# Graph attention layer with normalised ReLU features, masked softmax and residual

A Trainium2 kernel in raw Bass, and a series of changes to it. Each change is traced through the code, then its result is given.

Each batch is normalised in T row tiles, rectified, and split into fp16 high and low parts; two dot products per row give the attention terms in `dots`. The counts of `d_row_ready` fix Q = 4 and T = 16, so a batch has 64 steps, each of which forms one block of scores, exponentiates it on scalar and multiplies it into `acc` and `acc_rest` on tensor. Adjacency rows become bf16 masks, and a gate built from each row's largest neighbour shifts the allowed scores and pushes the others far down. Sync issues the DMAs, gpsimd does the small per-row arithmetic, and vector does statistics, masks and scores and shares the final scaling with scalar. Every cross-engine order is a hand-written semaphore count, and the next batch's preparation is interleaved at fixed steps such as `NORM_STEP` and `ROWS_STEP`.

## The inputs

The reference program's inputs, by name, type and shape:

~~~text
x: float32 [8, 2048, 512]
adj: int32 [8, 2048, 2048]
L0_gnn_attn_w_src: float32 [512]
L0_gnn_attn_w_dst: float32 [512]
L0_gnn_attn_b: float32 [1]
~~~

## The kernel

This version passes the check below.

~~~python
from contextlib import ExitStack
import concourse.bass as bass
from concourse import mybir
F32 = mybir.dt.float32
F16 = mybir.dt.float16
BF16 = mybir.dt.bfloat16
I32 = mybir.dt.int32
ALU = mybir.AluOpType
ACT = mybir.ActivationFunctionType
AX = mybir.AxisListType
P = 128
SLOPE = 0.2
STEEP = 1.0 - SLOPE
EPS = 1e-5
P_SCALE = 4096.0
H_SCALE = 512.0
TINY = 2.0 ** -60
ROW_SCALE = 2.0 ** -65
LOWEST = -3.0e38
class Batch:
    def __init__(self, index, units, tiles, quarters, rows, slot, first=False, last=False):
        self.index, self.units, self.tiles, self.quarters, self.rows = index, units, tiles, quarters, rows
        self.slot = slot
        self.first = first
        self.last = last
def gnn_layer(nc, x, adj, w_src, w_dst, attn_b, out):
    B, N, H = x.shape
    T = N // P
    WIDE = 4
    Q = T // WIDE
    I = WIDE * P
    STEPS = Q * T
    MAIN = 460
    REST = H - MAIN
    HC = H + 2
    AHEAD = 2
    x_rows = x.rearrange("b n h -> (b n) h")
    adj_rows = adj.rearrange("b i j -> (b i) j")
    out_rows = out.rearrange("b n h -> (b n) h")
    row_scratch = nc.dram_tensor("row_scratch", [B, 2 * T * P], F32, kind="Internal").ap()
    HALVES = 2
    PER_QUARTER = 6
    NORM_STEP = [T * (t // PER_QUARTER) + 1 + 2 * (t % PER_QUARTER) for t in range(T)]
    SUM_STEP = [s + 3 if s % T < T - 5 else s + 5 for s in NORM_STEP]
    ROWS_STEP = SUM_STEP[-1] + 2
    D_MIN_STEP = (Q - 1) * T
    MASK_STEP = [[q * T + 3 * k for k in range(WIDE)] for q in range(Q)]
    TOP_STEP = [[[s + 1 + h for h in range(HALVES)] for s in MASK_STEP[q]] for q in range(Q)]
    MASK_STEP[Q - 1][0] = D_MIN_STEP - 2
    GATE_STEP = [TOP_STEP[q][WIDE - 1][HALVES - 1] for q in range(Q)]
    FIRST_MASK = [8, 10, 13, 15]
    FIRST_LOAD = [4, 6, 12, 14]
    nc.disable_value_cache = True
    with ExitStack() as ctx:
        def sb(name, shape, dt):
            return ctx.enter_context(nc.sbuf_tensor(name, shape, dt))
        def ps(name, shape, dt):
            return ctx.enter_context(nc.psum_tensor(name, shape, dt))
        def sem(name):
            return ctx.enter_context(nc.semaphore(name))
        adj_int = sb("adj_int", [P, 2, N], I32)
        mask = sb("mask", [P, 2, WIDE, N], BF16)
        gate_diag = sb("gate_diag", [P, 2, WIDE, P], BF16)
        h_hi = sb("h_hi", [P, 2, T, HC], F16)
        h_lo = sb("h_lo", [P, 2, T, HC], F16)
        x_norm = sb("x_norm", [P, 4, H], F32)
        x_res = sb("x_res", [P, WIDE, H], F32)
        out_sb = sb("out_sb", [P, WIDE, H], F32)
        h_full = sb("h_full", [P, 2, H], F32)
        prod = sb("prod", [P, 2, H], F32)
        prod_junk = sb("prod_junk", [P, 2, H], BF16)
        max_junk = sb("max_junk", [P, N], BF16)
        score = sb("score", [P, 2, I], F32)
        prob = sb("prob", [P, 2, I], F32)
        prob_hi = sb("prob_hi", [P, 4, I], F16)
        prob_lo = sb("prob_lo", [P, 4, I], F16)
        d_row = sb("d_row", [P, N], F32)
        s_row = sb("s_row", [P, 2, I], F32)
        w_src_b = sb("w_src_b", [P, H], F32)
        w_dst_b = sb("w_dst_b", [P, H], F32)
        bias_b = sb("bias_b", [P, 1], F32)
        bias_steep = sb("bias_steep", [P, 1], F32)
        ident_f = sb("ident_f", [P, P], F32)
        ident_b = sb("ident_b", [P, P], BF16)
        ones_f = sb("ones_f", [P, P], F32)
        d_diag = sb("d_diag", [P, 2, P], F32)
        ident_i = sb("ident_i", [P, P], I32)
        stats = sb("stats", [P, 2, 6], F32)
        mean_var = sb("mean_var", [P, 2, 2], F32)
        var_eps = sb("var_eps", [P, 1], F32)
        minus_half = sb("minus_half", [P, 1], F32)
        rstd = sb("rstd", [P, 2], F32)
        shift = sb("shift", [P, 2], F32)
        dots = sb("dots", [P, 2 * T], F32)
        d_steep = sb("d_steep", [P, T], F32)
        s_steep = sb("s_steep", [P, T], F32)
        exp_bias = sb("exp_bias", [P, T], F32)
        d_min = sb("d_min", [P, 1], F32)
        lift_raw = sb("lift_raw", [P, 1], F32)
        lift = sb("lift", [P, 1], F32)
        rows_sb = sb("rows_sb", [2 * T, P], F32)
        row_mul = sb("row_mul", [2 * T, 1], F32)
        row_add = sb("row_add", [2 * T, 1], F32)
        d_part = sb("d_part", [P, HALVES, WIDE], F32)
        d_top = sb("d_top", [P, WIDE], F32)
        d_max = sb("d_max", [P, WIDE], F32)
        w_low = sb("w_low", [P, WIDE], F32)
        w_high = sb("w_high", [P, WIDE], F32)
        w_sum = sb("w_sum", [P, WIDE], F32)
        w_pos = sb("w_pos", [P, WIDE], F32)
        w_max = sb("w_max", [P, WIDE], F32)
        gate = sb("gate", [P, WIDE], F32)
        rest_sb = sb("rest_sb", [P, WIDE, REST], F32)
        inv_sum = sb("inv_sum", [P, WIDE], F32)
        acc = ps("acc", [P, WIDE, 512], F32)
        acc_rest = ps("acc_rest", [P, 512], F32)
        gate_ps = [ps(f"gate_ps{i}", [P, 512], F32) for i in range(2)]
        rows_ps = ps("rows_ps", [P, 512], F32)
        weights_loaded = sem("weights_loaded")
        adj_loaded = [sem(f"adj_loaded{i}") for i in range(2)]
        x_norm_loaded = [sem(f"x_norm_loaded{i}") for i in range(4)]
        x_res_loaded = [sem(f"x_res_loaded{i}") for i in range(WIDE)]
        stored = [sem(f"stored{i}") for i in range(WIDE)]
        rows_written = sem("rows_written")
        d_row_ready = sem("d_row_ready")
        s_row_loaded = [sem(f"s_row_loaded{i}") for i in range(2)]
        const_step = sem("const_step")
        consts_ready = sem("consts_ready")
        bias_scaled = sem("bias_scaled")
        stats_raw = sem("stats_raw")
        stats_ready = sem("stats_ready")
        var_ready = sem("var_ready")
        rstd_ready = sem("rstd_ready")
        shift_ready = sem("shift_ready")
        h_full_ready = sem("h_full_ready")
        h_hi_ready = sem("h_hi_ready")
        h_lo_ready = sem("h_lo_ready")
        prod_ready = sem("prod_ready")
        dot_ready = sem("dot_ready")
        d_diag_ready = sem("d_diag_ready")
        d_spread = sem("d_spread")
        rows_turned = sem("rows_turned")
        rows_ready = sem("rows_ready")
        d_min_ready = sem("d_min_ready")
        lift_raw_ready = sem("lift_raw_ready")
        lift_ready = sem("lift_ready")
        s_steep_ready = sem("s_steep_ready")
        d_steep_ready = sem("d_steep_ready")
        exp_bias_ready = sem("exp_bias_ready")
        adj_fixed = sem("adj_fixed")
        mask_ready = sem("mask_ready")
        part_ready = sem("part_ready")
        d_top_ready = sem("d_top_ready")
        d_max_ready = sem("d_max_ready")
        w_parts_ready = sem("w_parts_ready")
        w_sum_ready = sem("w_sum_ready")
        w_pos_ready = sem("w_pos_ready")
        w_max_ready = sem("w_max_ready")
        gate_ready = sem("gate_ready")
        gate_diag_ready = sem("gate_diag_ready")
        mask_turned = sem("mask_turned")
        score_ready = sem("score_ready")
        prob_ready = sem("prob_ready")
        prob_hi_ready = sem("prob_hi_ready")
        prob_lo_ready = sem("prob_lo_ready")
        unit_done = sem("unit_done")
        acc_ready = sem("acc_ready")
        inv_ready = sem("inv_ready")
        acc_read = [sem(f"acc_read{w}") for w in range(WIDE)]
        rest_ready = sem("rest_ready")
        rest_read = sem("rest_read")
        rest_added = sem("rest_added")
        x_added = [sem(f"x_added{w}") for w in range(WIDE)]
        def known_below(n, limit):
            return isinstance(n, int) and n < limit
        def batch_at(n):
            return Batch(n, STEPS * n, T * n, Q * n, N * n, n % 2, n == 0, n == B - 1)
        def over_batches(eng, body):
            with eng.Fori(0, B // 2 - 1) as pair:
                held = [eng.snap(pair * (2 * c)) for c in (1, STEPS, T, Q, N)]
                b0, b1, b2 = (Batch(*(h + c * k for h, c in zip(held, (1, STEPS, T, Q, N))), k % 2)
                              for k in range(3))
                body(b0, b1)
                body(b1, b2)
            body(batch_at(B - 2), batch_at(B - 1))
            body(batch_at(B - 1), None)
        first = batch_at(0)
        block = ctx.enter_context(nc.Block())
        @block.sync
        def _(sp):
            def load_x_norm(b, i):
                if not (b.first and i < 4):
                    sp.wait_ge(h_full_ready, b.tiles + i - 3)
                sp.dma_start(x_norm[:, i % 4, :], x_rows[bass.ds(b.rows + P * i, P), :]) \
                    .then_inc(x_norm_loaded[i % 4], 16)
            def load_adj(b, i):
                if not (b.first and i < 2):
                    sp.wait_ge(mask_ready, b.tiles + i - 1)
                sp.dma_start(adj_int[:, i % 2, :], adj_rows[bass.ds(b.rows + P * i, P), :]) \
                    .then_inc(adj_loaded[i % 2], 16)
            def wait_result(g, w):
                if w % 2 == 0:
                    sp.wait_ge(acc_read[w], g + 2)
                else:
                    sp.wait_ge(x_added[w], g + 1)
                sp.wait_ge(rest_added, g + 2)
            def load_x_res(b, q):
                for w in range(WIDE):
                    if not (b.first and q == 0):
                        wait_result(b.quarters + q - 1, w)
                    sp.dma_start(x_res[:, w, :], x_rows[bass.ds(b.rows + I * q + P * w, P), :]) \
                        .then_inc(x_res_loaded[w], 16)
            def store(b, q):
                for w in range(WIDE):
                    wait_result(b.quarters + q, w)
                    sp.dma_start(out_rows[bass.ds(b.rows + I * q + P * w, P), :], out_sb[:, w, :]) \
                        .then_inc(stored[w], 16)
            def write_rows(nb):
                sp.wait_ge(rows_ready, nb.index + 1)
                sp.dma_start(row_scratch[bass.ds(nb.index, 1), :].rearrange("a (r p) -> (a r) p", p=P), rows_sb[:, :]) \
                    .then_inc(rows_written, 16)
            def load_d_row(nb):
                sp.wait_ge(d_top_ready, nb.quarters)
                sp.wait_ge(rows_written, 16 * (nb.index + 1))
                sp.dma_start(d_row[:, :], row_scratch[bass.ds(nb.index, 1), 0:N].partition_broadcast(P)) \
                    .then_inc(d_row_ready, 16)
            def load_s_row(b, q):
                if not (b.first and q == 0):
                    sp.wait_ge(score_ready, b.units + T * (q - 1) + 1)
                sp.wait_ge(rows_written, 16 * (b.index + 1))
                sp.dma_start(s_row[:, q % 2, :],
                             row_scratch[bass.ds(b.index, 1), N + I * q:N + I * (q + 1)].partition_broadcast(P)) \
                    .then_inc(s_row_loaded[q % 2], 16)
            for t in range(T):
                load_x_norm(first, t)
                if t == 1:
                    sp.dma_start(w_src_b[:, :], w_src.rearrange("(a h) -> a h", a=1).partition_broadcast(P)) \
                        .then_inc(weights_loaded, 16)
                    sp.dma_start(w_dst_b[:, :], w_dst.rearrange("(a h) -> a h", a=1).partition_broadcast(P)) \
                        .then_inc(weights_loaded, 16)
                    sp.dma_start(bias_b[:, :], attn_b.rearrange("(a h) -> a h", a=1).partition_broadcast(P)) \
                        .then_inc(weights_loaded, 16)
                for k in range(WIDE):
                    if t == FIRST_LOAD[k]:
                        load_adj(first, k)
            write_rows(first)
            load_s_row(first, 0)
            for i in range(T, T + 4):
                load_x_norm(first, i)
            for i in range(WIDE, WIDE + 2):
                load_adj(first, i)
            load_x_res(first, 0)
            def steps(b, after):
                for s in range(STEPS):
                    q = s // T
                    for p in range(Q):
                        for k in range(WIDE):
                            i = WIDE * (p + 1) + k + 2
                            if s == MASK_STEP[p][k] and (i < T or after):
                                load_adj(b, i)
                    if s % T == 1 and q > 0:
                        store(b, q - 1)
                        load_x_res(b, q)
                    for t in range(T):
                        if s == NORM_STEP[t] + 2 and after and (t + 4 < T or not after.last):
                            load_x_norm(after, t + 4)
                    if s == ROWS_STEP and after:
                        write_rows(after)
                        load_d_row(after)
                    if s == q * T + 10 and q < Q - 1:
                        load_s_row(b, q + 1)
                    if s == (Q - 1) * T + 10 and after:
                        load_s_row(after, 0)
                store(b, Q - 1)
                if after:
                    load_x_res(after, 0)
            over_batches(sp, steps)
            for w in range(WIDE):
                sp.wait_ge(stored[w], 16 * (B * Q + 1))
        @block.gpsimd
        def _(pool):
            nc.gpsimd.memset(ident_f[:, :], 0.0).then_inc(const_step, 1)
            nc.gpsimd.memset(minus_half[:, :], -0.5).then_inc(consts_ready, 1)
            nc.gpsimd.memset(row_mul[:, :], STEEP).then_inc(const_step, 1)
            pool.wait_ge(const_step, 2)
            nc.gpsimd.memset(row_mul[0:T, :], ROW_SCALE).then_inc(consts_ready, 1)
            nc.gpsimd.affine_select(out=ident_f[:, :], in_=ident_f[:, :], compare_op=ALU.not_equal, fill=1.0,
                                    base=0, pattern=[[-1, P]], channel_multiplier=1).then_inc(const_step, 1)
            pool.wait_ge(const_step, 3)
            nc.gpsimd.tensor_copy(ident_b[:, :], ident_f[:, :]).then_inc(consts_ready, 1)
            nc.gpsimd.tensor_copy(ident_i[:, :], ident_f[:, :]).then_inc(consts_ready, 1)
            nc.gpsimd.memset(h_hi[:, :, :, H:HC], H_SCALE).then_inc(consts_ready, 1)
            nc.gpsimd.memset(ones_f[:, :], 1.0).then_inc(consts_ready, 1)
            pool.wait_ge(bias_scaled, 1)
            nc.gpsimd.tensor_copy(row_add[:, :], bias_steep[0:2 * T, :]).then_inc(bias_scaled, 1)
            pool.wait_ge(bias_scaled, 2)
            nc.gpsimd.memset(row_add[0:T, :], 0.0).then_inc(consts_ready, 1)
            pool.wait_ge(consts_ready, 7)
            def norm_scalars(nb, t):
                n = nb.tiles + t
                pool.wait_ge(stats_ready, n + 1)
                pool.nop(nofuse=True)
                nc.gpsimd.tensor_scalar(var_eps[:, :], mean_var[:, t % 2, 1:2], EPS, H_SCALE ** -2,
                                        ALU.add, ALU.mult).then_inc(var_ready, 1)
                if not known_below(n, 2):
                    pool.wait_ge(h_full_ready, n - 1)
                pool.wait_ge(var_ready, n + 1)
                nc.gpsimd.tensor_tensor(rstd[:, t % 2:t % 2 + 1], var_eps[:, :], minus_half[:, :],
                                        ALU.pow).then_inc(rstd_ready, 1)
                pool.wait_ge(rstd_ready, n + 1)
                pool.nop(nofuse=True)
                nc.gpsimd.tensor_scalar(shift[:, t % 2:t % 2 + 1], mean_var[:, t % 2, 0:1], rstd[:, t % 2:t % 2 + 1],
                                        -1.0, ALU.mult, ALU.mult).then_inc(shift_ready, 1)
            def norm_products(nb, t):
                n = nb.tiles + t
                pool.wait_ge(h_full_ready, n + 1)
                for v, w in enumerate((w_dst_b, w_src_b)):
                    pool.wait_ge(dot_ready, 2 * n - 1 + v)
                    nc.gpsimd.tensor_tensor(prod[:, v, :], h_full[:, t % 2, :], w[:, :],
                                            ALU.mult).then_inc(prod_ready, 1)
            def norm_low(nb, t):
                pool.wait_ge(h_hi_ready, nb.tiles + t + 1)
                nc.gpsimd.tensor_tensor(h_lo[:, nb.slot, t, 0:H], h_full[:, t % 2, :], h_hi[:, nb.slot, t, 0:H],
                                        ALU.subtract).then_inc(h_lo_ready, 1)
            def batch_scalars(nb):
                pool.wait_ge(d_min_ready, nb.index + 1)
                pool.nop(nofuse=True)
                nc.gpsimd.tensor_scalar(lift_raw[:, :], d_min[:, :], -SLOPE / ROW_SCALE, 1.0,
                                        ALU.mult, ALU.add).then_inc(lift_raw_ready, 1)
                if not nb.first:
                    pool.wait_ge(gate_ready, nb.quarters)
                    pool.wait_ge(exp_bias_ready, nb.index)
                pool.wait_ge(lift_raw_ready, nb.index + 1)
                pool.nop(nofuse=True)
                nc.gpsimd.tensor_scalar(lift[:, :], lift_raw[:, :], 1.0, None, ALU.max).then_inc(lift_ready, 1)
                pool.wait_ge(dot_ready, 2 * nb.tiles + 2 * T)
                pool.nop(nofuse=True)
                nc.gpsimd.tensor_scalar(s_steep[:, :], dots[:, T:2 * T], STEEP, bias_steep[:, 0:1],
                                        ALU.mult, ALU.add).then_inc(s_steep_ready, 1)
            def fix_adj(nb, q, k):
                t = WIDE * q + k
                pool.wait_ge(adj_loaded[k % 2], 8 * nb.tiles + 16 * (t // 2 + 1))
                nc.gpsimd.tensor_tensor(adj_int[:, k % 2, t * P:(t + 1) * P], adj_int[:, k % 2, t * P:(t + 1) * P],
                                        ident_i[:, :], ALU.add).then_inc(adj_fixed, 1)
            def gates(nb, q):
                g = nb.quarters + q
                pool.wait_ge(d_top_ready, g + 1)
                pool.nop(nofuse=True)
                nc.gpsimd.tensor_scalar(d_max[:, :], d_top[:, :], TINY, 1.0 / ROW_SCALE,
                                        ALU.add, ALU.mult).then_inc(d_max_ready, 1)
                pool.wait_ge(d_max_ready, g + 1)
                pool.wait_ge(s_steep_ready, nb.index + 1)
                pool.nop(nofuse=True)
                nc.gpsimd.tensor_scalar(w_low[:, :], d_max[:, :], SLOPE, None, ALU.mult).then_inc(w_parts_ready, 1)
                nc.gpsimd.tensor_scalar(w_high[:, :], d_max[:, :], STEEP, None, ALU.mult).then_inc(w_parts_ready, 1)
                pool.wait_ge(w_parts_ready, 2 * (g + 1))
                nc.gpsimd.tensor_tensor(w_sum[:, :], w_high[:, :], s_steep[:, WIDE * q:WIDE * (q + 1)],
                                        ALU.add).then_inc(w_sum_ready, 1)
                pool.wait_ge(w_sum_ready, g + 1)
                pool.nop(nofuse=True)
                nc.gpsimd.tensor_scalar(w_pos[:, :], w_sum[:, :], 0.0, None, ALU.max).then_inc(w_pos_ready, 1)
                pool.wait_ge(w_pos_ready, g + 1)
                nc.gpsimd.tensor_tensor(w_max[:, :], w_low[:, :], w_pos[:, :], ALU.add).then_inc(w_max_ready, 1)
                pool.wait_ge(w_max_ready, g + 1)
                pool.wait_ge(lift_ready, nb.index + 1)
                pool.nop(nofuse=True)
                if not known_below(g, 1):
                    pool.wait_ge(gate_diag_ready, g)
                    pool.nop(nofuse=True)
                nc.gpsimd.tensor_scalar(gate[:, :], w_max[:, :], lift[:, 0:1], -1.0 / TINY,
                                        ALU.add, ALU.mult).then_inc(gate_ready, 1)
            def add_x(b, q, w):
                g = b.quarters + q
                pool.wait_ge(acc_read[w], g + 2)
                pool.wait_ge(x_res_loaded[w], 16 * g + 16)
                nc.gpsimd.tensor_tensor(out_sb[:, w, 0:MAIN], out_sb[:, w, 0:MAIN], x_res[:, w, 0:MAIN],
                                        ALU.add).then_inc(x_added[w], 1)
            for t in range(T + 1):
                if t < T:
                    norm_scalars(first, t)
                if t > 0:
                    norm_low(first, t - 1)
                for k in range(WIDE):
                    if t == FIRST_MASK[k] - 2:
                        fix_adj(first, 0, k)
            batch_scalars(first)
            gates(first, 0)
            def steps(b, after):
                for s in range(STEPS):
                    q = s // T
                    for p in range(Q):
                        nq, nb = (p + 1, b) if p < Q - 1 else (0, after)
                        if nb:
                            for k in range(WIDE):
                                if s == max(MASK_STEP[p][k] - 2, 0):
                                    fix_adj(nb, nq, k)
                            if s == GATE_STEP[p]:
                                gates(nb, nq)
                    if s % T == 0 and q > 0:
                        add_x(b, q - 1, 1)
                        add_x(b, q - 1, 3)
                    if after:
                        done = NORM_STEP.index(s - 2) if s - 2 in NORM_STEP else None
                        if done is not None:
                            norm_products(after, done)
                        if s in NORM_STEP:
                            norm_scalars(after, NORM_STEP.index(s))
                        if done is not None:
                            norm_low(after, done)
                        if s == D_MIN_STEP:
                            batch_scalars(after)
                add_x(b, Q - 1, 1)
                add_x(b, Q - 1, 3)
            over_batches(pool, steps)
        @block.scalar
        def _(act):
            def normalise(nb, t):
                n = nb.tiles + t
                act.wait_ge(x_norm_loaded[t % 4], 4 * nb.tiles + 16 * (t // 4 + 1))
                act.wait_ge(shift_ready, n + 1)
                if not known_below(n, 2):
                    act.wait_ge(h_lo_ready, n - 1)
                    if nb.first:
                        act.wait_ge(dot_ready, 2 * (n - 1))
                nc.scalar.activation(h_full[:, t % 2, :], x_norm[:, t % 4, :], ACT.Relu,
                                     bias=shift[:, t % 2:t % 2 + 1],
                                     scale=rstd[:, t % 2:t % 2 + 1]).then_inc(h_full_ready, 1)
                act.wait_ge(h_full_ready, n + 1)
                if not nb.first:
                    act.wait_ge(unit_done, nb.units - STEPS + 1)
                nc.scalar.activation(h_hi[:, nb.slot, t, 0:H], h_full[:, t % 2, :],
                                     ACT.Copy).then_inc(h_hi_ready, 1)
            def sum_products(nb, t):
                n = nb.tiles + t
                for v in range(2):
                    act.wait_ge(prod_ready, 2 * (n - T) + v + 1)
                    if t == 0 and v == 0 and not nb.first:
                        act.wait_ge(rows_turned, nb.index)
                        act.wait_ge(s_steep_ready, nb.index)
                        act.wait_ge(d_steep_ready, nb.index)
                        act.wait_ge(exp_bias_ready, nb.index)
                    nc.scalar.activation(prod_junk[:, v, :], prod[:, v, :], ACT.Copy, scale=1.0 / H_SCALE,
                                         accum_out=dots[:, v * T + t:v * T + t + 1]).then_inc(dot_ready, 1)
            def set_exp_bias(nb):
                if not nb.first:
                    act.wait_ge(prob_ready, nb.units)
                act.wait_ge(lift_ready, nb.index + 1)
                act.wait_ge(dot_ready, 2 * nb.tiles + 2 * T)
                nc.scalar.activation(exp_bias[:, :], dots[:, 0:T], ACT.Identity,
                                     bias=lift[:, 0:1]).then_inc(exp_bias_ready, 1)
            def probabilities(b, s):
                u = b.units + s
                j = s % T
                act.wait_ge(score_ready, u + 1)
                if s == 0:
                    act.wait_ge(exp_bias_ready, b.index + 1)
                nc.scalar.activation(prob[:, s % 2, :], score[:, s % 2, :], ACT.Exp,
                                     bias=exp_bias[:, j:j + 1]).then_inc(prob_ready, 1)
                act.wait_ge(prob_ready, u + 1)
                nc.scalar.activation(prob_hi[:, s % 4, :], prob[:, s % 2, :], ACT.Copy,
                                     scale=P_SCALE).then_inc(prob_hi_ready, 1)
            def scale_result(b, q, w):
                g = b.quarters + q
                act.wait_ge(inv_ready, g + 1)
                act.wait_ge(stored[w], 16 * g + 16)
                if w < WIDE - 1:
                    act.wait_ge(acc_ready, (WIDE - 1) * g + w + 1)
                else:
                    act.wait_ge(unit_done, b.units + T * (q + 1))
                nc.scalar.activation(out_sb[:, w, 0:MAIN], acc[:, w, 0:MAIN], ACT.Copy,
                                     scale=inv_sum[:, w:w + 1]).then_inc(acc_read[w], 1)
            def spread_diagonal(t):
                act.wait_ge(dot_ready, 2 * t + 1)
                if t > 1:
                    act.wait_ge(d_spread, t - 1)
                nc.scalar.activation(d_diag[:, t % 2, :], ident_f[:, :], ACT.Copy,
                                     scale=dots[:, t:t + 1]).then_inc(d_diag_ready, 1)
            def take_d_row(w):
                act.wait_ge(d_spread, WIDE * (w + 1))
                nc.scalar.activation(d_row[:, I * w:I * (w + 1)], acc[:, w, 0:I], ACT.Copy,
                                     scale=ROW_SCALE).then_inc(d_row_ready, 16 // WIDE)
            act.wait_ge(weights_loaded, 48)
            nc.scalar.activation(bias_steep[:, :], bias_b[:, :], ACT.Copy, scale=STEEP).then_inc(bias_scaled, 1)
            act.wait_ge(consts_ready, 7)
            for t in range(T + 3):
                if t < T:
                    normalise(first, t)
                if t > 2:
                    spread_diagonal(t - 3)
                    if (t - 3) % WIDE == WIDE - 1:
                        take_d_row((t - 3) // WIDE)
            set_exp_bias(first)
            for s in range(AHEAD):
                probabilities(first, s)
            def steps(b, after):
                for s in range(STEPS):
                    a = s + AHEAD
                    if a == STEPS and after:
                        set_exp_bias(after)
                    if s % T == T - 1:
                        scale_result(b, s // T, 1)
                    if a < STEPS or after:
                        probabilities(b if a < STEPS else after, a % STEPS)
                    if after:
                        for t in range(T):
                            if s == NORM_STEP[t] + 2:
                                normalise(after, t)
                            if s == SUM_STEP[t]:
                                sum_products(after, t)
                    if s % T == T - 1:
                        scale_result(b, s // T, 3)
            over_batches(act, steps)
        @block.vector
        def _(dve):
            def norm_stats(nb, t):
                n = nb.tiles + t
                dve.wait_ge(x_norm_loaded[t % 4], 4 * nb.tiles + 16 * (t // 4 + 1))
                nc.vector.bn_stats(stats[:, t % 2, :], x_norm[:, t % 4, :]).then_inc(stats_raw, 1)
            def norm_mean_var(nb, t):
                n = nb.tiles + t
                dve.wait_ge(stats_raw, n + 1)
                if not known_below(n, 2):
                    dve.wait_ge(shift_ready, n - 1)
                dve.nop(nofuse=True)
                nc.vector.bn_aggr(mean_var[:, t % 2, :], stats[:, t % 2, :]).then_inc(stats_ready, 1)
            def first_dots(t):
                dve.wait_ge(h_full_ready, t + 1)
                for v, w in enumerate((w_dst_b, w_src_b)):
                    if t > 0:
                        dve.wait_ge(dot_ready, 2 * t - 1 + v)
                    dve.nop(nofuse=True)
                    nc.vector.tensor_tensor_reduce(max_junk[:, v * H:(v + 1) * H], h_full[:, t % 2, :], w[:, :],
                                                   1.0 / H_SCALE, 0.0, ALU.mult, ALU.add,
                                                   dots[:, v * T + t:v * T + t + 1]).then_inc(dot_ready, 1)
            def take_rows(nb):
                dve.wait_ge(consts_ready, 7)
                dve.wait_ge(rows_turned, nb.index + 1)
                if not nb.first:
                    dve.wait_ge(rows_written, 16 * nb.index)
                nc.vector.tensor_scalar(rows_sb[:, :], rows_ps[0:2 * T, 0:P], row_mul[:, 0:1], row_add[:, 0:1],
                                        ALU.mult, ALU.add).then_inc(rows_ready, 1)
            def take_d_min(nb):
                dve.wait_ge(d_row_ready, 16 * (nb.index + 1))
                if not nb.first:
                    dve.wait_ge(lift_raw_ready, nb.index)
                nc.vector.tensor_reduce(d_min[:, :], d_row[:, :], AX.X, ALU.min).then_inc(d_min_ready, 1)
            def make_mask(nb, q, k):
                g = nb.quarters + q
                dve.wait_ge(adj_fixed, nb.tiles + WIDE * q + k + 1)
                if not known_below(g, 2):
                    dve.wait_ge(mask_turned, T * (g - 1) + 1)
                nc.vector.tensor_scalar(mask[:, q % 2, k, :], adj_int[:, k % 2, :], 0.0, TINY,
                                        ALU.is_equal, ALU.max).then_inc(mask_ready, 1)
            def search_mask(nb, q, k, h):
                n = nb.tiles + WIDE * q + k
                g = nb.quarters + q
                cols = slice(h * N // HALVES, (h + 1) * N // HALVES)
                if h == 0:
                    dve.wait_ge(mask_ready, n + 1)
                if known_below(n, WIDE):
                    dve.wait_ge(d_row_ready, 16 * (h + 1) // HALVES)
                elif h == 0:
                    dve.wait_ge(d_row_ready, 16 * (nb.index + 1))
                if known_below(n, WIDE):
                    dve.wait_ge(dot_ready, 2 * T)
                    if k + h:
                        dve.wait_ge(part_ready, WIDE * h + k)
                else:
                    dve.wait_ge(part_ready, HALVES * n)
                if k == 0 and not known_below(g, 1):
                    dve.wait_ge(d_top_ready, g)
                dve.nop(nofuse=True)
                nc.vector.tensor_tensor_reduce(max_junk[:, cols], d_row[:, cols], mask[:, q % 2, k, cols], 1.0,
                                               LOWEST, ALU.subtract, ALU.max,
                                               d_part[:, h, k:k + 1]).then_inc(part_ready, 1)
            def join_parts(nb, q):
                g = nb.quarters + q
                dve.wait_ge(part_ready, HALVES * WIDE * (g + 1))
                if not known_below(g, 1):
                    dve.wait_ge(d_max_ready, g)
                nc.vector.tensor_tensor(d_top[:, :], d_part[:, 0, :], d_part[:, 1, :],
                                        ALU.max).then_inc(d_top_ready, 1)
            def set_d_steep(nb):
                if not nb.first:
                    dve.wait_ge(score_ready, nb.units)
                dve.wait_ge(dot_ready, 2 * nb.tiles + 2 * T)
                nc.vector.tensor_scalar(d_steep[:, :], dots[:, 0:T], -STEEP, None,
                                        ALU.mult).then_inc(d_steep_ready, 1)
            def scores(b, s):
                u = b.units + s
                q, j = s // T, s % T
                if s == 0:
                    dve.wait_ge(d_steep_ready, b.index + 1)
                if j == 0:
                    dve.wait_ge(s_row_loaded[q % 2], 8 * b.quarters + 16 * (q // 2 + 1))
                dve.wait_ge(mask_turned, u + 1)
                nc.vector.scalar_tensor_tensor(score[:, s % 2, :], s_row[:, q % 2, :], d_steep[:, j:j + 1],
                                               gate_ps[s % 2][:, 0:I], ALU.max, ALU.add).then_inc(score_ready, 1)
            def low_halves(b, s):
                u = b.units + s
                dve.wait_ge(prob_hi_ready, u + 1)
                nc.vector.scalar_tensor_tensor(prob_lo[:, s % 4, :], prob[:, s % 2, :], P_SCALE,
                                               prob_hi[:, s % 4, :], ALU.mult,
                                               ALU.subtract).then_inc(prob_lo_ready, 1)
            def take_rest(b, q):
                g = b.quarters + q
                dve.wait_ge(rest_ready, g + 1)
                dve.wait_ge(rest_added, g + 1)
                for w in range(1, WIDE, 2):
                    dve.wait_ge(acc_read[w], g + 1)
                columns = acc_rest[:, 0:WIDE * (REST + 1)].rearrange("p (w c) -> p w c", w=WIDE)
                nc.vector.reciprocal(inv_sum[:, :], columns[:, :, REST]).then_inc(inv_ready, 1)
                nc.vector.tensor_copy(rest_sb[:, :, :], columns[:, :, 0:REST]).then_inc(rest_read, 1)
            def finish(b, q, w):
                g = b.quarters + q
                dve.wait_ge(acc_ready, (WIDE - 1) * g + w + 1)
                dve.wait_ge(inv_ready, g + 1)
                dve.wait_ge(x_res_loaded[w], 16 * g + 16)
                dve.wait_ge(stored[w], 16 * g + 16)
                nc.vector.scalar_tensor_tensor(out_sb[:, w, 0:MAIN], acc[:, w, 0:MAIN], inv_sum[:, w:w + 1],
                                               x_res[:, w, 0:MAIN], ALU.mult, ALU.add).then_inc(acc_read[w], 1)
            def finish_rest(b, q):
                g = b.quarters + q
                dve.wait_ge(rest_read, g + 2)
                for w in range(WIDE):
                    if w % 2:
                        dve.wait_ge(x_res_loaded[w], 16 * g + 16)
                        dve.wait_ge(stored[w], 16 * g + 16)
                    last = nc.vector.scalar_tensor_tensor(out_sb[:, w, MAIN:H], rest_sb[:, w, 0:REST],
                                                          inv_sum[:, w:w + 1], x_res[:, w, MAIN:H],
                                                          ALU.mult, ALU.add)
                last.then_inc(rest_added, 1)
            def diagonals(nb, q):
                g = nb.quarters + q
                dve.wait_ge(gate_ready, g + 1)
                if not known_below(g, 2):
                    dve.wait_ge(mask_turned, T * (g - 1) + 1)
                for k in range(WIDE):
                    last = nc.vector.tensor_scalar(gate_diag[:, q % 2, k, :], ident_b[:, :], gate[:, k:k + 1],
                                                   None, ALU.mult)
                last.then_inc(gate_diag_ready, 1)
            dve.sem_inc(rest_read, 1)
            dve.sem_inc(rest_added, 1)
            for w in range(WIDE):
                dve.sem_inc(acc_read[w], 1)
                dve.sem_inc(stored[w], 16)
            for t in range(T + 2):
                if t < T:
                    norm_stats(first, t)
                    norm_mean_var(first, t)
                if t == 0:
                    dve.wait_ge(weights_loaded, 48)
                if t > 1:
                    first_dots(t - 2)
                for k in range(WIDE):
                    if t == FIRST_MASK[k]:
                        make_mask(first, 0, k)
            for k in range(WIDE):
                search_mask(first, 0, k, 0)
                if k == 1:
                    take_rows(first)
                    set_d_steep(first)
            take_d_min(first)
            for k in range(WIDE):
                search_mask(first, 0, k, 1)
            join_parts(first, 0)
            diagonals(first, 0)
            scores(first, 0)
            scores(first, 1)
            low_halves(first, 0)
            def steps(b, after):
                for s in range(STEPS):
                    q = s // T
                    a = s + AHEAD
                    if a == STEPS and after:
                        set_d_steep(after)
                    if a < STEPS or after:
                        scores(b if a < STEPS else after, a % STEPS)
                    if s % T == T - 1:
                        take_rest(b, q)
                    if a - 1 < STEPS or after:
                        low_halves(b if a - 1 < STEPS else after, (a - 1) % STEPS)
                    if s % T == T - 1:
                        finish(b, q, 0)
                        finish(b, q, 2)
                    if s % T == 0 and q > 0:
                        finish_rest(b, q - 1)
                    if after:
                        for t in range(T):
                            if s == NORM_STEP[t]:
                                norm_stats(after, t)
                        if s == ROWS_STEP:
                            take_rows(after)
                        if s == D_MIN_STEP:
                            take_d_min(after)
                    for p in range(Q):
                        nq, nb = (p + 1, b) if p < Q - 1 else (0, after)
                        if nb:
                            for k in range(WIDE):
                                if s == MASK_STEP[p][k]:
                                    make_mask(nb, nq, k)
                                for h in range(HALVES):
                                    if s == TOP_STEP[p][k][h]:
                                        search_mask(nb, nq, k, h)
                            if s == GATE_STEP[p]:
                                join_parts(nb, nq)
                            if s == GATE_STEP[p] + 2:
                                diagonals(nb, nq)
                    if after:
                        for t in range(T):
                            if s == NORM_STEP[t]:
                                norm_mean_var(after, t)
                finish_rest(b, Q - 1)
            over_batches(dve, steps)
        @block.tensor
        def _(pe):
            def turn_rows(nb):
                pe.wait_ge(dot_ready, 2 * nb.tiles + 2 * T)
                if not nb.first:
                    pe.wait_ge(rows_ready, nb.index)
                nc.tensor.transpose(rows_ps[0:2 * T, 0:P], dots[:, :], ident_f[:, :]).then_inc(rows_turned, 1)
            def turn_masks(b, s):
                u = b.units + s
                q, j = s // T, s % T
                if j == 0:
                    pe.wait_ge(gate_diag_ready, b.quarters + q + 1)
                    pe.wait_ge(mask_ready, b.tiles + WIDE * (q + 1))
                for k in range(WIDE):
                    last = nc.tensor.matmul(gate_ps[s % 2][:, k * P:(k + 1) * P],
                                            mask[:, q % 2, k, j * P:(j + 1) * P], gate_diag[:, q % 2, k, :],
                                            start=True, stop=True)
                last.then_inc(mask_turned, 1)
            def multiply(b, s):
                u = b.units + s
                q, j = s // T, s % T
                if s == 0:
                    pe.wait_ge(h_lo_ready, b.tiles + T)
                hi = h_hi[:, b.slot, j, :]
                lo = h_lo[:, b.slot, j, :]
                start, stop = j == 0, j == T - 1
                if start:
                    pe.wait_ge(rest_read, b.quarters + q + 1)
                for w in range(WIDE):
                    p_hi = prob_hi[:, s % 4, w * P:(w + 1) * P]
                    p_lo = prob_lo[:, s % 4, w * P:(w + 1) * P]
                    c = w * (REST + 1)
                    rest = acc_rest[:, c:c + REST + 1]
                    nc.tensor.matmul(rest, p_hi, hi[:, MAIN:H + 1], start=start and w == 0, stop=False,
                                     skip_group_check=True)
                    nc.tensor.matmul(acc_rest[:, c:c + REST], p_hi, lo[:, MAIN:H], start=False, stop=False,
                                     skip_group_check=True)
                    last = nc.tensor.matmul(rest, p_lo, hi[:, MAIN:H + 1], start=False, stop=stop,
                                            skip_group_check=True)
                if stop:
                    last.then_inc(rest_ready, 1)
                for w in range(WIDE):
                    if start:
                        pe.wait_ge(acc_read[w], b.quarters + q + 1)
                    p_hi = prob_hi[:, s % 4, w * P:(w + 1) * P]
                    p_lo = prob_lo[:, s % 4, w * P:(w + 1) * P]
                    main = acc[:, w, 0:MAIN]
                    nc.tensor.matmul(main, p_hi, hi[:, 0:MAIN], start=start, stop=False)
                    nc.tensor.matmul(main, p_hi, lo[:, 0:MAIN], start=False, stop=False)
                    last = nc.tensor.matmul(main, p_lo, hi[:, 0:MAIN], start=False, stop=stop)
                    if stop and w < WIDE - 1:
                        last.then_inc(acc_ready, 1)
                last.then_inc(unit_done, 1)
            pe.wait_ge(consts_ready, 7)
            for t in range(T):
                pe.wait_ge(d_diag_ready, t + 1)
                nc.tensor.matmul(acc[:, t // WIDE, P * (t % WIDE):P * (t % WIDE + 1)], ones_f[:, :],
                                 d_diag[:, t % 2, :], start=True, stop=True).then_inc(d_spread, 1)
            turn_rows(first)
            turn_masks(first, 0)
            turn_masks(first, 1)
            def steps(b, after):
                for s in range(STEPS):
                    a = s + AHEAD
                    if s == ROWS_STEP and after:
                        turn_rows(after)
                    pe.wait_ge(prob_lo_ready, b.units + s + 1)
                    if a < STEPS or after:
                        turn_masks(b if a < STEPS else after, a % STEPS)
                    multiply(b, s)
            over_batches(pe, steps)
_INS = ["x", "adj", "L0_gnn_attn_w_src", "L0_gnn_attn_w_dst", "L0_gnn_attn_b"]
def kernel(**inputs):
    import numpy as _np
    import concourse.bacc as _bacc
    from concourse import mybir as _mybir
    from concourse.bass_utils import run_bass_kernel_spmd as _run
    nc = _bacc.Bacc("TRN2", target_bir_lowering=False, num_devices=1)
    arrays, args = {}, []
    for name in _INS:
        a = _np.ascontiguousarray(inputs[name])
        arrays[f"in_{name}_dram"] = a
        args.append(nc.dram_tensor(f"in_{name}_dram", a.shape, _mybir.dt.from_np(a.dtype), kind="ExternalInput").ap())
    x = arrays["in_x_dram"]
    args.append(nc.dram_tensor("out_0_dram", x.shape, _mybir.dt.from_np(x.dtype), kind="ExternalOutput").ap())
    gnn_layer(nc, *args)
    r = _run(nc, [arrays], core_ids=[0])
    return r.results[0]["out_0_dram"]
~~~

## The check

Each version is built for the chip and then run in the instruction-level simulator with its race detector on. The run must end, and the outputs must be finite and agree with the reference within bounds. A version can fail by a data race (a PSUM bank conflict among them), a semaphore race, a deadlock, NaN or inf, wrong values, a read of memory that it has not written, or a refusal by the build. The simulator fills memory that was never written with NaN and refuses most reads of bytes that still belong to an earlier tile.

## Change 1, to the kernel above

~~~diff
--- before.py
+++ after.py
@@ -231,19 +231,21 @@
                 sp.dma_start(s_row[:, q % 2, :],
                              row_scratch[bass.ds(b.index, 1), N + I * q:N + I * (q + 1)].partition_broadcast(P)) \
                     .then_inc(s_row_loaded[q % 2], 16)
+            sp.dma_start(w_src_b[:, :], w_src.rearrange("(a h) -> a h", a=1).partition_broadcast(P)) \
+                .then_inc(weights_loaded, 16)
+            sp.dma_start(w_dst_b[:, :], w_dst.rearrange("(a h) -> a h", a=1).partition_broadcast(P)) \
+                .then_inc(weights_loaded, 16)
+            sp.dma_start(bias_b[:, :], attn_b.rearrange("(a h) -> a h", a=1).partition_broadcast(P)) \
+                .then_inc(weights_loaded, 16)
             for t in range(T):
                 load_x_norm(first, t)
-                if t == 1:
-                    sp.dma_start(w_src_b[:, :], w_src.rearrange("(a h) -> a h", a=1).partition_broadcast(P)) \
-                        .then_inc(weights_loaded, 16)
-                    sp.dma_start(w_dst_b[:, :], w_dst.rearrange("(a h) -> a h", a=1).partition_broadcast(P)) \
-                        .then_inc(weights_loaded, 16)
-                    sp.dma_start(bias_b[:, :], attn_b.rearrange("(a h) -> a h", a=1).partition_broadcast(P)) \
-                        .then_inc(weights_loaded, 16)
-                for k in range(WIDE):
-                    if t == FIRST_LOAD[k]:
-                        load_adj(first, k)
+                if t == 4:
+                    load_adj(first, 0)
+                    load_adj(first, 1)
+            load_adj(first, 2)
+            load_adj(first, 3)
             write_rows(first)
+            load_d_row(first)
             load_s_row(first, 0)
             for i in range(T, T + 4):
                 load_x_norm(first, i)
@@ -290,7 +292,9 @@
             nc.gpsimd.tensor_copy(ident_b[:, :], ident_f[:, :]).then_inc(consts_ready, 1)
             nc.gpsimd.tensor_copy(ident_i[:, :], ident_f[:, :]).then_inc(consts_ready, 1)
             nc.gpsimd.memset(h_hi[:, :, :, H:HC], H_SCALE).then_inc(consts_ready, 1)
-            nc.gpsimd.memset(ones_f[:, :], 1.0).then_inc(consts_ready, 1)
+            pool.wait_ge(weights_loaded, 48)
+            pool.nop(nofuse=True)
+            nc.gpsimd.tensor_scalar(bias_steep[:, :], bias_b[:, :], STEEP, None, ALU.mult).then_inc(bias_scaled, 1)
             pool.wait_ge(bias_scaled, 1)
             nc.gpsimd.tensor_copy(row_add[:, :], bias_steep[0:2 * T, :]).then_inc(bias_scaled, 1)
             pool.wait_ge(bias_scaled, 2)
@@ -557,20 +561,22 @@
                 cols = slice(h * N // HALVES, (h + 1) * N // HALVES)
                 if h == 0:
                     dve.wait_ge(mask_ready, n + 1)
+                junk = h
                 if known_below(n, WIDE):
+                    junk = k % HALVES
                     dve.wait_ge(d_row_ready, 16 * (h + 1) // HALVES)
-                elif h == 0:
-                    dve.wait_ge(d_row_ready, 16 * (nb.index + 1))
-                if known_below(n, WIDE):
                     dve.wait_ge(dot_ready, 2 * T)
-                    if k + h:
-                        dve.wait_ge(part_ready, WIDE * h + k)
+                    if k > 1 or h:
+                        dve.wait_ge(part_ready, WIDE * h + k - 1)
                 else:
-                    dve.wait_ge(part_ready, HALVES * n)
-                if k == 0 and not known_below(g, 1):
-                    dve.wait_ge(d_top_ready, g)
+                    if h == 0:
+                        dve.wait_ge(d_row_ready, 16 * (nb.index + 1))
+                    dve.wait_ge(part_ready, HALVES * n + h - 1)
+                    if k == 0:
+                        dve.wait_ge(d_top_ready, g)
                 dve.nop(nofuse=True)
-                nc.vector.tensor_tensor_reduce(max_junk[:, cols], d_row[:, cols], mask[:, q % 2, k, cols], 1.0,
+                nc.vector.tensor_tensor_reduce(max_junk[:, junk * N // HALVES:(junk + 1) * N // HALVES],
+                                               d_row[:, cols], mask[:, q % 2, k, cols], 1.0,
                                                LOWEST, ALU.subtract, ALU.max,
                                                d_part[:, h, k:k + 1]).then_inc(part_ready, 1)
             def join_parts(nb, q):
@@ -647,11 +653,12 @@
             for t in range(T + 2):
                 if t < T:
                     norm_stats(first, t)
-                    norm_mean_var(first, t)
-                if t == 0:
+                if t == 2:
                     dve.wait_ge(weights_loaded, 48)
                 if t > 1:
                     first_dots(t - 2)
+                if t < T:
+                    norm_mean_var(first, t)
                 for k in range(WIDE):
                     if t == FIRST_MASK[k]:
                         make_mask(first, 0, k)
~~~

The change moves the weight loads and `norm_mean_var`, puts a `bias_steep` computation on gpsimd in place of the `ones_f` memset, adds `load_d_row(first)`, and alternates halves of `max_junk` in `search_mask`. Two things are to be checked: whether `consts_ready` reaches every count waited for, with `ones_f` written before its matmuls, and whether `d_row` and `d_row_ready` receive exactly the writes and increments their readers assume.

`consts_ready` gets 1 each from `minus_half`, `row_mul[0:T, :]`, `ident_b`, `ident_i`, `h_hi` and `row_add[0:T, :]`. That is six, against waits for 7 on gpsimd, scalar, vector and tensor, so the kernel must stall, with `ones_f` unwritten. `d_row_ready` would get 4 from each of four `take_d_row` calls and 16 more from `load_d_row(first)`, 32 where 16 is assumed. Both writers of `d_row` lie behind the unmet 7, so that surplus is never reached.

Ahead of those waits gpsimd now runs `nc.gpsimd.tensor_scalar(bias_steep[:, :], bias_b[:, :], STEEP, None, ALU.mult)`. The scalar block still opens with `nc.scalar.activation(bias_steep[:, :], bias_b[:, :], ACT.Copy, scale=STEEP)`. The only wait on another engine's work ahead of either is `weights_loaded` at 48, supplied by the three DMAs at the head of the sync queue.

Neither engine waits for the other, so `bias_steep` has two unordered writers. Both store STEEP times the bias, so this clash alone would not harm a chip. The race detector meets it once the weights land, before the stall leaves every engine parked.

Verdict: it fails with a data race.

Result: the version failed with a data race.

~~~text
RaceCondition: Single-core race (core 0)
WRITE(bias_steep) without proper synchronization with prior op WRITE(bias_steep) which is Activation instruction #1, but this WRITE is only synchronized with Activation instructions through #0.
Prior Instruction I-6325 : ACT Activation wait:S[weights_loaded]>=48 out=[dt.float32@bias_steep_set:[[1, 128], [1, 1]]] in=[dt.float32@bias_b_set:[[1, 128], [1, 1]], 0, 0.8, 0] func=ActivationFunctionType.Copy  update:S[bias_scaled]++1
Current Instruction I-2779 :  PL TensorScalarPtr out=[dt.float32@bias_steep_set:[[1, 128], [1, 1]]] in=[dt.float32@bias_b_set:[[1, 128], [1, 1]], 0.8] op0=AluOpType.mult reverse0=False op1=AluOpType.bypass reverse1=False apply_transpose=False is_tensor_scalar_addr=False is_scalar_tensor_tensor=False is_tensor_tensor_scan=False negate_second_output=False  update:S[bias_scaled]++1
~~~

## Change 2, to the kernel above

~~~diff
--- before.py
+++ after.py
@@ -557,20 +557,22 @@
                 cols = slice(h * N // HALVES, (h + 1) * N // HALVES)
                 if h == 0:
                     dve.wait_ge(mask_ready, n + 1)
+                junk = h
                 if known_below(n, WIDE):
+                    junk = k % HALVES
                     dve.wait_ge(d_row_ready, 16 * (h + 1) // HALVES)
-                elif h == 0:
-                    dve.wait_ge(d_row_ready, 16 * (nb.index + 1))
-                if known_below(n, WIDE):
                     dve.wait_ge(dot_ready, 2 * T)
-                    if k + h:
-                        dve.wait_ge(part_ready, WIDE * h + k)
+                    if k > 1 or h:
+                        dve.wait_ge(part_ready, WIDE * h + k - 1)
                 else:
-                    dve.wait_ge(part_ready, HALVES * n)
-                if k == 0 and not known_below(g, 1):
-                    dve.wait_ge(d_top_ready, g)
+                    if h == 0:
+                        dve.wait_ge(d_row_ready, 16 * (nb.index + 1))
+                    dve.wait_ge(part_ready, HALVES * n + h - 1)
+                    if k == 0:
+                        dve.wait_ge(d_top_ready, g)
                 dve.nop(nofuse=True)
-                nc.vector.tensor_tensor_reduce(max_junk[:, cols], d_row[:, cols], mask[:, q % 2, k, cols], 1.0,
+                nc.vector.tensor_tensor_reduce(max_junk[:, junk * N // HALVES:(junk + 1) * N // HALVES],
+                                               d_row[:, cols], mask[:, q % 2, k, cols], 1.0,
                                                LOWEST, ALU.subtract, ALU.max,
                                                d_part[:, h, k:k + 1]).then_inc(part_ready, 1)
             def join_parts(nb, q):
@@ -647,11 +649,12 @@
             for t in range(T + 2):
                 if t < T:
                     norm_stats(first, t)
-                    norm_mean_var(first, t)
-                if t == 0:
+                if t == 2:
                     dve.wait_ge(weights_loaded, 48)
                 if t > 1:
                     first_dots(t - 2)
+                if t < T:
+                    norm_mean_var(first, t)
                 for k in range(WIDE):
                     if t == FIRST_MASK[k]:
                         make_mask(first, 0, k)
~~~

The change lets consecutive `search_mask` calls write alternating halves of `max_junk` with a `part_ready` wait one count lower, and moves `norm_mean_var` behind `first_dots` in the first batch. Two things are to be checked: whether each half of `max_junk` is rewritten only after its previous writer has finished, and whether `first_dots(t - 2)` can complete without the `norm_mean_var` call that now follows it.

In the prologue, number the `search_mask` calls i = WIDE * h + k, 0 to 7. Call i writes half `k % HALVES`, which is i % 2, so that half's previous writer is call i - 2. From i = 2 the wait is `part_ready` at i - 1, the increments of calls 0 to i - 2, since VectorE's queue is strict FIFO (the Trainium skill, PSUM page). Calls 0 and 1 wait for `dot_ready` at 2 * T, past every `first_dots` write. Later, call 2 * n + h writes half h and waits for 2 * n + h - 1. At the seam, n = 4 with h = 0 waits for 7, which covers call 6, the last on half 0.

`first_dots(t - 2)` waits for `h_full_ready` at t - 1. `normalise(first, t - 2)` needs `shift_ready` at t - 1, fed by `norm_mean_var(first, t - 2)` two iterations back. It also needs `dot_ready` at 2 * (t - 3) and `h_lo_ready` at t - 3, both from tile t - 4. Tile t's statistics are not asked for. The `weights_loaded` wait still precedes `first_dots(0)`.

Verdict: it passes the check.

Result: the version passed the check.

## Change 3, on top of change 2

~~~diff
--- before.py
+++ after.py
@@ -43,10 +43,10 @@
     NORM_STEP = [T * (t // PER_QUARTER) + 1 + 2 * (t % PER_QUARTER) for t in range(T)]
     SUM_STEP = [s + 3 if s % T < T - 5 else s + 5 for s in NORM_STEP]
     ROWS_STEP = SUM_STEP[-1] + 2
-    D_MIN_STEP = (Q - 1) * T
+    D_MIN_STEP = ROWS_STEP + 2
     MASK_STEP = [[q * T + 3 * k for k in range(WIDE)] for q in range(Q)]
     TOP_STEP = [[[s + 1 + h for h in range(HALVES)] for s in MASK_STEP[q]] for q in range(Q)]
-    MASK_STEP[Q - 1][0] = D_MIN_STEP - 2
+    MASK_STEP[Q - 1][0] = (Q - 1) * T - 2
     GATE_STEP = [TOP_STEP[q][WIDE - 1][HALVES - 1] for q in range(Q)]
     FIRST_MASK = [8, 10, 13, 15]
     FIRST_LOAD = [4, 6, 12, 14]
@@ -95,6 +95,8 @@
         d_steep = sb("d_steep", [P, T], F32)
         s_steep = sb("s_steep", [P, T], F32)
         exp_bias = sb("exp_bias", [P, T], F32)
+        d_low = sb("d_low", [P, 1], F32)
+        d_low_diag = sb("d_low_diag", [P, P], F32)
         d_min = sb("d_min", [P, 1], F32)
         lift_raw = sb("lift_raw", [P, 1], F32)
         lift = sb("lift", [P, 1], F32)
@@ -141,6 +143,9 @@
         d_spread = sem("d_spread")
         rows_turned = sem("rows_turned")
         rows_ready = sem("rows_ready")
+        d_low_ready = sem("d_low_ready")
+        d_low_diag_ready = sem("d_low_diag_ready")
+        d_low_spread = sem("d_low_spread")
         d_min_ready = sem("d_min_ready")
         lift_raw_ready = sem("lift_raw_ready")
         lift_ready = sem("lift_ready")
@@ -322,10 +327,17 @@
                 pool.wait_ge(h_hi_ready, nb.tiles + t + 1)
                 nc.gpsimd.tensor_tensor(h_lo[:, nb.slot, t, 0:H], h_full[:, t % 2, :], h_hi[:, nb.slot, t, 0:H],
                                         ALU.subtract).then_inc(h_lo_ready, 1)
+            def d_low_diagonal(nb):
+                pool.wait_ge(d_low_ready, nb.index + 1)
+                if not nb.first:
+                    pool.wait_ge(d_low_spread, nb.index)
+                pool.nop(nofuse=True)
+                nc.gpsimd.tensor_scalar(d_low_diag[:, :], ident_f[:, :], d_low[:, 0:1], None,
+                                        ALU.mult).then_inc(d_low_diag_ready, 1)
             def batch_scalars(nb):
                 pool.wait_ge(d_min_ready, nb.index + 1)
                 pool.nop(nofuse=True)
-                nc.gpsimd.tensor_scalar(lift_raw[:, :], d_min[:, :], -SLOPE / ROW_SCALE, 1.0,
+                nc.gpsimd.tensor_scalar(lift_raw[:, :], d_min[:, :], -SLOPE, 1.0,
                                         ALU.mult, ALU.add).then_inc(lift_raw_ready, 1)
                 if not nb.first:
                     pool.wait_ge(gate_ready, nb.quarters)
@@ -383,6 +395,7 @@
                 for k in range(WIDE):
                     if t == FIRST_MASK[k] - 2:
                         fix_adj(first, 0, k)
+            d_low_diagonal(first)
             batch_scalars(first)
             gates(first, 0)
             def steps(b, after):
@@ -407,6 +420,8 @@
                             norm_scalars(after, NORM_STEP.index(s))
                         if done is not None:
                             norm_low(after, done)
+                        if s == ROWS_STEP:
+                            d_low_diagonal(after)
                         if s == D_MIN_STEP:
                             batch_scalars(after)
                 add_x(b, Q - 1, 1)
@@ -539,11 +554,16 @@
                     dve.wait_ge(rows_written, 16 * nb.index)
                 nc.vector.tensor_scalar(rows_sb[:, :], rows_ps[0:2 * T, 0:P], row_mul[:, 0:1], row_add[:, 0:1],
                                         ALU.mult, ALU.add).then_inc(rows_ready, 1)
+            def take_d_low(nb):
+                dve.wait_ge(dot_ready, 2 * nb.tiles + 2 * T)
+                if not nb.first:
+                    dve.wait_ge(d_low_diag_ready, nb.index)
+                nc.vector.tensor_reduce(d_low[:, :], dots[:, 0:T], AX.X, ALU.min).then_inc(d_low_ready, 1)
             def take_d_min(nb):
-                dve.wait_ge(d_row_ready, 16 * (nb.index + 1))
+                dve.wait_ge(d_low_spread, nb.index + 1)
                 if not nb.first:
                     dve.wait_ge(lift_raw_ready, nb.index)
-                nc.vector.tensor_reduce(d_min[:, :], d_row[:, :], AX.X, ALU.min).then_inc(d_min_ready, 1)
+                nc.vector.tensor_reduce(d_min[:, :], rows_ps[:, P:2 * P], AX.X, ALU.min).then_inc(d_min_ready, 1)
             def make_mask(nb, q, k):
                 g = nb.quarters + q
                 dve.wait_ge(adj_fixed, nb.tiles + WIDE * q + k + 1)
@@ -660,6 +680,8 @@
                         make_mask(first, 0, k)
             for k in range(WIDE):
                 search_mask(first, 0, k, 0)
+                if k == 0:
+                    take_d_low(first)
                 if k == 1:
                     take_rows(first)
                     set_d_steep(first)
@@ -694,6 +716,7 @@
                                 norm_stats(after, t)
                         if s == ROWS_STEP:
                             take_rows(after)
+                            take_d_low(after)
                         if s == D_MIN_STEP:
                             take_d_min(after)
                     for p in range(Q):
@@ -720,8 +743,13 @@
             def turn_rows(nb):
                 pe.wait_ge(dot_ready, 2 * nb.tiles + 2 * T)
                 if not nb.first:
-                    pe.wait_ge(rows_ready, nb.index)
+                    pe.wait_ge(d_min_ready, nb.index)
                 nc.tensor.transpose(rows_ps[0:2 * T, 0:P], dots[:, :], ident_f[:, :]).then_inc(rows_turned, 1)
+            def spread_d_low(nb):
+                pe.wait_ge(d_low_diag_ready, nb.index + 1)
+                pe.wait_ge(rows_ready, nb.index + 1)
+                nc.tensor.matmul(rows_ps[:, P:2 * P], ones_f[:, :], d_low_diag[:, :],
+                                 start=True, stop=True).then_inc(d_low_spread, 1)
             def turn_masks(b, s):
                 u = b.units + s
                 q, j = s // T, s % T
@@ -774,6 +802,7 @@
                 nc.tensor.matmul(acc[:, t // WIDE, P * (t % WIDE):P * (t % WIDE + 1)], ones_f[:, :],
                                  d_diag[:, t % 2, :], start=True, stop=True).then_inc(d_spread, 1)
             turn_rows(first)
+            spread_d_low(first)
             turn_masks(first, 0)
             turn_masks(first, 1)
             def steps(b, after):
@@ -781,6 +810,8 @@
                     a = s + AHEAD
                     if s == ROWS_STEP and after:
                         turn_rows(after)
+                    if s == D_MIN_STEP and after:
+                        spread_d_low(after)
                     pe.wait_ge(prob_lo_ready, b.units + s + 1)
                     if a < STEPS or after:
                         turn_masks(b if a < STEPS else after, a % STEPS)
~~~

The change derives `d_min` from `dots` through `d_low`, a diagonal and a ones matmul into `rows_ps`, instead of reducing `d_row`, and moves `D_MIN_STEP` to two steps after `ROWS_STEP`. Two things are to be checked: whether PE writes and vector reads of the `rows_ps` bank never overlap, and whether the waits among `take_d_low`, `d_low_diagonal`, `spread_d_low` and `take_d_min` form no cycle.

`rows_ps` is `[P, 512]` fp32, 2 KiB per partition, one bank. Each batch touches it four times. `turn_rows` writes; `take_rows` reads after `rows_turned`; `spread_d_low` writes after `pe.wait_ge(rows_ready, nb.index + 1)`; `take_d_min` reads after `dve.wait_ge(d_low_spread, nb.index + 1)`. The next batch's `turn_rows` waits for `d_min_ready` at its own index, raised by that last read. Each access waits for the one before, so tensor and vector alternate.

`take_d_low` needs `dot_ready`, `d_low_diagonal` needs `d_low_ready`, and `spread_d_low` needs `d_low_diag_ready` and `rows_ready`. Vector issues `take_d_low` and `take_rows` ahead of `take_d_min`, in the prologue and in `steps`. There the first two stand at step 44 and `take_d_min` at 46, with `spread_d_low` at the head of tensor's step 46. `batch_scalars` also wants `gate_ready`, whose last `gates` call stands at step 43. Reuse waits at `nb.index` ask only for the previous batch, so no circle closes.

`dots` is safe too: `sum_products` waits for `s_steep_ready`, which gpsimd raises behind `d_min_ready`.

Verdict: it passes the check.

Result: the version passed the check.

## Change 4, on top of change 3

~~~diff
--- before.py
+++ after.py
@@ -747,7 +747,8 @@
                 nc.tensor.transpose(rows_ps[0:2 * T, 0:P], dots[:, :], ident_f[:, :]).then_inc(rows_turned, 1)
             def spread_d_low(nb):
                 pe.wait_ge(d_low_diag_ready, nb.index + 1)
-                pe.wait_ge(rows_ready, nb.index + 1)
+                if not nb.first:
+                    pe.wait_ge(d_min_ready, nb.index)
                 nc.tensor.matmul(rows_ps[:, P:2 * P], ones_f[:, :], d_low_diag[:, :],
                                  start=True, stop=True).then_inc(d_low_spread, 1)
             def turn_masks(b, s):
~~~

The change replaces the `rows_ready` wait in `spread_d_low` with a wait on the previous batch's `d_min_ready`, which the first batch skips. Two things are to be checked: whether the matmul into `rows_ps[:, P:2 * P]` is ordered after `take_rows` has read that bank in every batch, and whether `take_d_min` has finished reading those columns before the next batch's matmul rewrites them.

In the first batch vector issues `search_mask` for k = 0, then `take_d_low(first)`, then `search_mask` for k = 1, and only then `take_rows(first)`. `d_low_ready` lets gpsimd run `d_low_diagonal(first)`, which raises `d_low_diag_ready` to 1. With `nb.first` set, that is now the only semaphore `spread_d_low(first)` waits for after the transpose. So the matmul into `rows_ps[:, P:2 * P]` is ordered after `take_d_low` and not after `take_rows`. `take_rows` in turn waits for `rows_turned` at 1, the transpose alone, so nothing orders the two.

They share a bank: `rows_ps` is 512 fp32 per partition. The matmul writes all 128 partitions and `take_rows` reads the first 2 * T = 32. By the Trainium skill's PSUM page, a TensorE write and a VectorE read on one bank and quadrant at once collide even at disjoint columns, so a chip can be harmed too.

The new wait guards `take_d_min` of the previous batch, but `turn_rows` already waits for the same `d_min_ready` count two steps earlier on tensor. Those columns stay safe; the first batch's `take_rows` does not.

Verdict: it fails with a data race.

Result: the version failed with a data race.

~~~text
PsumBankConflict: PSUM bank conflict (core 0): DVE READ(rows_ps) and the earlier PE WRITE(rows_ps) both use PSUM bank 7, partitions 0-31, and nothing orders them: the earlier instruction is PE instruction #18 and engine DVE is only synchronized with PE instructions through #17. Two engines may not access one 2048-byte PSUM bank within the same 32-partition quadrant at the same time, reads included and whether or not their bytes overlap (here partitions 0-127 on PE and 0-31 on DVE): the bank is one single-ported RAM per partition and the hardware does not arbitrate. On trn2 the NEFF runs to completion and NRT reports TRAINIUM_NC_ERROR_TYPE_PSUM_COLLISION (NRT_EXEC_COMPLETED_WITH_ERR, code 1004), a colliding read can return corrupted data and a colliding Activation or DVE write is mostly dropped; measured for every pairing of a PE write, an Activation read or write and a DVE read or write in one block, clean across quadrants and across banks. Order the two with a semaphore wait, or put them on different banks. (neuron-cc's scheduler fences such pairs, in a pass concourse does not run; Tile serializes the accesses to each PSUM bank.)
[cut]
~~~
